# A change to a kernel

A Trainium2 kernel in raw Bass. Each change is traced through the code before it is run; then its result is given, and at the end why.

## The inputs

From the reference program:

~~~python
kernel_name = 'mk_xattn_seq_d2_seqx_r4_e4fad8'
~~~

The reference program's inputs, by name, type and shape:

~~~text
x: float32 [4, 512, 320]
ctx_2048: float32 [4, 512, 512]
fside_S_0: float32 [512]
L0_xattn_Wq: float32 [320, 320]
L0_xattn_Wk: float32 [320, 512]
L0_xattn_Wv: float32 [320, 512]
L0_xattn_Wk_ip: float32 [320, 512]
L0_xattn_Wv_ip: float32 [320, 512]
L0_xattn_Wo: float32 [320, 320]
L0_xattn_bo: float32 [320]
L1_xattn_W_q: float32 [320, 320]
L1_xattn_W_k: float32 [512, 320]
L1_xattn_W_v: float32 [512, 320]
L1_xattn_W_k_ip: float32 [512, 320]
L1_xattn_W_v_ip: float32 [512, 320]
L1_xattn_W_out: float32 [320, 320]
L1_xattn_b_out: float32 [320]
~~~

## The kernel

This version passes the check below. Parts that the changes do not touch are left out, as marked.

~~~python
from contextlib import ExitStack
import concourse.bass as bass
from concourse import mybir
ACT = mybir.ActivationFunctionType
ALU = mybir.AluOpType
AX = mybir.AxisListType
F32 = mybir.dt.float32
F32R = mybir.dt.float32r
P = 128
BATCH, S, C, E, T = 4, 512, 320, 512, 512
HEADS, D = 20, 16
TEXT0 = 77
IPN = 4
TEXT1 = T - IPN
SCALE = float(D) ** -0.5
SEM_SCALE = 0.5
EPS = 1e-12
SC = S // P
TB = T // P
EB = E // P
CB = [P, P, C - 2 * P]
CBN = len(CB)
PART = D
SCORE_ROWS = 3 * PART
FULL_ROWS = 2 * SCORE_ROWS
SHIFT_ROW = FULL_ROWS
SHIFT_ROWS = 2
ALL_ROWS = SHIFT_ROW + SHIFT_ROWS
SLOTS = 4
TURNS = HEADS // SLOTS
SLOT_LOADS = 2 * 16
ROW_PARTS = {"q": (0, 0, 1), "k": (0, 1, 0)}
STORES = CBN * 3 * 16
FIRST_LOADS = 2 * 3 * 16
HEAD_LOADS = FIRST_LOADS + (TURNS - 1) * SLOT_LOADS
V0W = 2 * (D + 1)
V0S = 2 * V0W
GA = T - P
GV = GA + D
GW = GV + D
GN = TEXT1 - P
OUT1 = 24
A1, V1, NA, NB = 0, IPN, IPN + D, IPN + D + 1
HO = IPN + 2 * D
SZW = IPN + 1
NEXT = (
# ... lines 47 to 51 left out
JOBS = (
# ... lines 53 to 63 left out
LATE = [("g", i) for i in range(TB)] + [("v1", t) for t in range(TB)] + [("ipn", 0), ("vip", 0)]
BETWEEN = [("v0t", 0)] + [("v0i", t) for t in range(TB)] + [("tr1", m) for m in range(CBN)] + [("y", m) for m in range(CBN)]
JOB = {(name, m): k for k, (name, m, _) in enumerate(JOBS)}
FIRST_NEXT = JOB["k0", 0]
FREED_BY = [e for _, _, e in JOBS]
BEFORE = {e: [x for _, _, x in NEXT].count(e) for e in "AD"}
PER_B = {e: FREED_BY.count(e) for e in "AD"}
HIGHS = ("k1", "q1", "k0", "q0")
FIRST = "first"
RING = 4
RING_NEXT = {("k0", 0): 2, ("k0", 1): 3, ("k0", 2): 0, ("q0", 0): 1, ("q0", 1): 2, ("q0", 2): 3}
RING_BEFORE = {("q0", 1): ("k0", 0), ("q0", 2): ("k0", 1)}
WEIGHTS = 16 * (4 + 6 + 2 * CBN + 1)
CREDIT = 8
CREDIT1 = 2 * CREDIT
def build(nc, xT, ctxT, mask, wq0, wk0, wv0, wki0, wvi0, wo0, bo0, wq1, wk1, wv1, wki1, wvi1, wo1, bo1, outT):
    with ExitStack() as ctx:
        def sb(name, shape, dt=F32):
            return ctx.enter_context(nc.sbuf_tensor(name, shape, dt))
        def sem(name):
            return ctx.enter_context(nc.semaphore(name))
        scratch = {n: nc.dram_tensor(f"parts_{n}", [3, HEADS, D, S], F32, kind="Internal").ap()
                   for n in ("k0", "q0", "k1", "q1")}
        vip_dram = nc.dram_tensor("vip_rows", [IPN, C], F32, kind="Internal").ap()
        w_small = {n: sb(f"w_{n}", [P, CBN, C]) for n in ("q0", "o0", "q1", "o1")}
        w_big = {n: sb(f"w_{n}", [P, EB, C]) for n in ("k0", "v0", "ki0", "vi0", "k1", "v1", "ki1", "vi1")}
        bias_o = [sb(f"bias_o{l}", [P, CBN]) for l in range(2)]
        mask_sb = sb("mask_sb", [P, SC])
        ctx_sb = sb("ctx_sb", [P, EB, T])
        x_sb = sb("x_sb", [P, CBN, S])
        x1_sb = sb("x1_sb", [P, CBN, S])
        ident = sb("ident", [P, P])
        ident_r = sb("ident_r", [P, P], F32R)
        ones = sb("ones", [P, 1])
        ip_rows = sb("ip_rows", [P, 1])
        v0_sb = sb("v0_sb", [P, 1 + TB, HEADS, D])
        v1_sb = sb("v1_sb", [P, TB, C])
        gram00 = [sb(f"gram00_{part}", [P, P], F32R) for part in ("high", "low")]
        gram = [sb(f"gram{p}", [P, TB, GW], F32R) for p in range(2)]
        gram_low = sb("gram_low", [P, TB, GA], F32R)
        ip_sq = sb("ip_sq", [P, EB, IPN])
        v0_slot = [sb(f"v0_slot{p}", [P, TB, V0S], F32R) for p in range(2)]
        vip = sb("vip", [IPN, C])
        vip_rep = sb("vip_rep", [P, IPN, C])
        q_slot = [sb(f"q_slot{i}", [ALL_ROWS, S], F32R) for i in range(SLOTS)]
        k_slot = [sb(f"k_slot{i}", [ALL_ROWS, T], F32R) for i in range(SLOTS)]
        row_max = [[sb(f"row_max{l}{p}", [P, SC, SHIFT_ROWS if l == 0 else 1], F32R) for p in range(2)] for l in range(2)]
        probsT = sb("probsT", [P, TB, S])
        probsT_high = [sb(f"probsT_high{p}", [P, TB, S], F32R) for p in range(2)]
        probsT_low = [sb(f"probsT_low{p}", [P, TB, S], F32R) for p in range(2)]
        probs = [sb(f"probs{p}", [P, SC, S]) for p in range(2)]
        half_high = sb("half_high", [P, SC, P], F32R)
        exp_bias = [sb(f"exp_bias{p}", [P, SC]) for p in range(2)]
        sz = [sb(f"sz{p}", [P, SC, SZW]) for p in range(2)]
        head_out = [sb(f"head_out{p}", [P, SC, HO + 2]) for p in range(2)]
        out_all = sb("out_all", [P, HEADS * SC * V0W])
        o0_all = out_all[:, :].rearrange("p (h c w) -> p h c w", h=HEADS, c=SC)
        o1_all = out_all[:, 0:HEADS * SC * OUT1].rearrange("p (h c w) -> p h c w", h=HEADS, c=SC)
        sz_all = sb("sz_all", [P, HEADS, SC, SZW])
        dump = sb("dump", [P, 16])
        ip_shift = probsT[0:1, 0, :]
        heads_out = probsT[:, :, 0:C]
        heads_outT = probs[0][:, 0:CBN, :]
        outT0 = [probs[0][0:V0S, p, :] for p in range(2)]
        nd = HEADS * SC
        stat = sb("stat", [P, nd, 8])
        root = sb("root", [P, nd + IPN])
        ip_norm2 = sb("ip_norm2", [P, IPN])
        rip = sb("rip", [P, IPN])
        fused = sb("fused", [P, nd, IPN])
        wide = [probs[i][:, :, :].rearrange("p c s -> p (c s)")[:, 0:nd * D].rearrange("p (n d) -> p n d", d=D)
                for i in range(2)]
        halves = {"k": [t[:, 0:CBN, :] for t in probsT_high], "q": [t[:, 0:CBN, :] for t in probsT_low]}
        parts = {n: halves[n[0]] for n in scratch}
        parts["q1"] = [x_sb[:, :, :].bitcast(F32R),
                       out_all[:, 0:CBN * S].rearrange("p (k s) -> p k s", k=CBN).bitcast(F32R)]
        ps_s = ctx.enter_context(nc.psum_tensor("ps_s", [P, 2, 512], F32))
        ps_t = ctx.enter_context(nc.psum_tensor("ps_t", [P, 2, 512], F32))
        ps_w = [ctx.enter_context(nc.psum_tensor(f"ps_w{i}", [P, 512], F32)) for i in range(2)]
        ps_b = ctx.enter_context(nc.psum_tensor("ps_b", [P, 512], F32))
        ps_m = ctx.enter_context(nc.psum_tensor("ps_m", [P, 512], F32))
        ring = [ps_s[:, 0, :], ps_s[:, 1, :], ps_t[:, 0, :], ps_t[:, 1, :]]
        late_ring = [ps_w[0][:, :], ps_w[1][:, :], ps_b[:, :]]
        late = {job: late_ring[i % len(late_ring)] for i, job in enumerate(LATE)}
        late.update({job: late_ring[i % len(late_ring)] for i, job in enumerate(BETWEEN)})
# ... lines 149 to 189 left out
        b_done, w_done = sem("b_done"), sem("w_done")
        zb_done, z_done = sem("zb_done"), sem("z_done")
        sz_moved, out_moved = sem("sz_moved"), sem("out_moved")
        def left_out(b, k):
            return b == BATCH - 1 if isinstance(b, int) and k > FIRST_NEXT else False
        def jobs_done(b, k):
            if b is FIRST:
                return k - FIRST_NEXT
            return len(JOBS) * b + k + (0 if left_out(b, k) else len(NEXT))
        def freed_value(b, e, k):
            if b is FIRST:
                return CREDIT + FREED_BY[FIRST_NEXT:k].count(e)
            return PER_B[e] * b + CREDIT + FREED_BY[:k].count(e) + (0 if left_out(b, k) else BEFORE[e])
        def wait_freed(eng, b, name, m):
            k = JOB[name, m]
            e = FREED_BY[k]
            eng.wait_ge(freed[e], freed_value(b, e, k + 1))
        def wait_job(eng, b, name, m):
            eng.wait_ge(job_done, jobs_done(b, JOB[name, m] + 1))
        def bank(name, m):
            if (name, m) in late:
                return late[name, m]
            return ring[RING_NEXT[name, m] if (name, m) in RING_NEXT else JOB[name, m] % RING]
        def run_batches(eng, batch):
            with eng.Fori(0, BATCH - 1) as b:
                batch(b, True)
            batch(BATCH - 1, False)
        def fill0(step, batch, b=FIRST):
            step(batch, -2, SLOTS - 2, -1, False, False, True, b)
            step(batch, -1, SLOTS - 1, -1, False, True, True, b)
        def run_heads0(step, eng, b):
            with eng.Fori(0, TURNS - 1) as turn:
                for k in range(SLOTS):
                    step(b, SLOTS * turn + k, k, turn, True, True, True)
            for k in range(SLOTS):
                step(b, HEADS - SLOTS + k, k, TURNS - 1, True, k < SLOTS - 1, k < SLOTS - 2)
        def run_heads(step, eng, b, after_first=None):
            step(b, -2, SLOTS - 2, -1, False, False, True)
            step(b, -1, SLOTS - 1, -1, False, True, True)
            if after_first:
                after_first()
            with eng.Fori(0, TURNS - 1) as turn:
                for k in range(SLOTS):
                    step(b, SLOTS * turn + k, k, turn, True, True, True)
            for k in range(SLOTS):
                step(b, HEADS - SLOTS + k, k, TURNS - 1, True, k < SLOTS - 1, k < SLOTS - 2)
        def load_ctx(eng, batch):
            eng.dma_start(ctx_sb[:, :, :], ctxT[batch, :, :].rearrange("(k p) t -> p k t", p=P)).then_inc(ctx_in, 16)
        def load_x(eng, batch):
            eng.dma_start(x_sb[:, 0:2, :], xT[batch, 0:2 * P, :].rearrange("(k p) s -> p k s", p=P)).then_inc(x_in, 16)
            eng.dma_start(x_sb[0:CB[2], 2, :], xT[batch, 2 * P:C, :]).then_inc(x_in, 16)
        block = ctx.enter_context(nc.Block())
        @block.sync
        def _(sp):
            def load_big(n, src, there):
                sp.dma_start(w_big[n][:, :, :], src.rearrange("(k p) n -> p k n", p=P)).then_inc(there, 16)
            def load_small(n, src, there):
                sp.dma_start(w_small[n][:, 0:2, :], src[0:2 * P, :].rearrange("(k p) n -> p k n", p=P)).then_inc(there, 16)
                sp.dma_start(w_small[n][0:CB[2], 2, :], src[2 * P:C, :]).then_inc(there, 16)
            sp.wait_ge(ip_shift_in, 1)
            for slot in k_slot:
                sp.dma_start(slot[ALL_ROWS - 1:ALL_ROWS, :].bitcast(F32), ip_shift[:, :]).then_inc(k_rows_in, 16)
            load_ctx(sp, 0)
            load_big("k0", wk0, weights0_in["k"])
# ... lines 254 to 262 left out
            for l, src in ((0, bo0), (1, bo1)):
                for m in range(CBN):
                    sp.dma_start(bias_o[l][0:CB[m], m:m + 1], src[m * P:m * P + CB[m], :]).then_inc(weights_in, 16)
            sp.dma_start(mask_sb[:, :], mask).then_inc(weights_in, 16)
            def store(name, m):
                for i, part in enumerate(ROW_PARTS[name[0]]):
                    dst = scratch[name][i, :, :, :].rearrange("h d s -> (h d) s")[P * m:P * m + CB[m], :]
                    sp.dma_start(dst, parts[name][part].bitcast(F32)[0:CB[m], m, :]).then_inc(stored[name], 16)
            def first_heads(l, name):
                for k in range(SLOTS):
                    slot = (q_slot if name[0] == "q" else k_slot)[k]
                    for i, part in enumerate(ROW_PARTS[name[0]]):
                        sp.dma_start(slot[PART * i:PART * i + PART, :].bitcast(F32),
                                     parts[name][part].bitcast(F32)[D * k:D * k + D, 0, :]).then_inc(slots_in[l][k], 16)
            def load_slots(b, l, n, k):
                used = HEADS * b + n - SLOTS + 1
                sp.wait_ge(pt_block[l], TB * used + CREDIT1)
                for slot, src in ((q_slot[k], scratch[f"q{l}"]), (k_slot[k], scratch[f"k{l}"])):
                    sp.dma_start(slot[0:SCORE_ROWS, :].bitcast(F32), src[:, n, :, :])\
                        .then_inc(slots_in[l][k], 16)
            def split_and_loaded(b, batch, l, names):
                for name in names:
                    for m in range(CBN):
                        wait_freed(sp, b, name, m)
                        sp.sem_inc(passed, 1)
                        if m == 0:
                            first_heads(l, name)
                        store(name, m)
                if l == 0 and b is not FIRST:
                    store_outputs(b)
                for name in names:
                    sp.wait_ge(stored[name], STORES * (batch + 1))
                sp.sem_inc(passed, 1)
                with sp.Fori(0, TURNS - 1) as turn:
                    for k in range(SLOTS):
                        load_slots(batch, l, SLOTS * turn + SLOTS + k, k)
            def store_outputs(b):
                for m in range(CBN):
                    wait_freed(sp, b, "y", m)
                    sp.sem_inc(passed, 1)
                    sp.dma_start(outT[b, m * P:m * P + CB[m], :], x1_sb[0:CB[m], m, :]).then_inc(y_out, 16)
            def repeat_ip_values(batch):
                sp.wait_ge(vip_stored, 16 * batch + 16)
                for i in range(IPN):
                    sp.dma_start(vip_rep[:, i, :], vip_dram[i:i + 1, :].to_broadcast([P, C])).then_inc(vip_rep_in, 16)
            split_and_loaded(FIRST, 0, 0, ("k0", "q0"))
            with sp.Fori(0, BATCH - 1) as b:
                split_and_loaded(b, b, 1, ("k1", "q1"))
                repeat_ip_values(b)
                split_and_loaded(b, b + 1, 0, ("k0", "q0"))
            split_and_loaded(BATCH - 1, BATCH - 1, 1, ("k1", "q1"))
            repeat_ip_values(BATCH - 1)
            store_outputs(BATCH - 1)
        @block.gpsimd
        def _(pool):
            nc.gpsimd.memset(ident[:, :], 0.0).then_inc(filled, 1)
            nc.gpsimd.memset(ones[:, :], 1.0).then_inc(filled, 1)
            nc.gpsimd.memset(out_all[:, 0:1], 0.0).then_inc(out_moved, CREDIT)
            nc.gpsimd.memset(out_all[:, 1:2], 0.0).then_inc(low_last, CREDIT)
            pool.wait_ge(filled, 2)
            nc.gpsimd.affine_select(out=ident[:, :], in_=ident[:, :], compare_op=ALU.not_equal, fill=1.0, base=0,
                                    pattern=[[-1, P]], channel_multiplier=1).then_inc(built, 1)
            def step0(b, n, k, turn, use, transposed, scores, last=FIRST):
                par = k % 2
                if scores:
                    pool.wait_ge(oT_moved, HEADS * b + n + 1 + CREDIT) if use else None
                    pool.sem_inc(passed, 1)
                    pieces = [(slice(0, 1), slice(0, D), v0_sb[:, 0:1, n + 2, :]),
# ... lines 331 to 341 left out
                if transposed:
                    pool.wait_ge(pt_block[0], TB * (HEADS * b + n + 1) + TB + CREDIT1)
                    nc.gpsimd.tensor_tensor(probsT_low[1 - par][:, TB - 1, :], probsT[:, TB - 1, :],
                                            probsT_high[1 - par][:, TB - 1, :].bitcast(F32), ALU.subtract).then_inc(low_last, 1)
            def values_of(b, head, par):
                src = v1_sb[:, :, :].rearrange("p t (h d) -> p t h d", d=D)[:, :, head, :]
                nc.gpsimd.tensor_copy(gram[par][:, :, GA:GV], src).then_inc(v_high, 1)
                pool.wait_ge(v_high, HEADS * b + head + 1)
                pool.sem_inc(passed, 1)
                nc.gpsimd.tensor_tensor(gram[par][:, :, GV:GW], src, gram[par][:, :, GA:GV].bitcast(F32), ALU.subtract)\
                    .then_inc(v_in, 1)
# ... lines 353 to 355 left out
                def less_half_high(of, head):
                    pool.wait_ge(half_high_in, head + 1)
                    pool.sem_inc(passed, 1)
                    nc.gpsimd.tensor_tensor(probs[of][:, :, 0:P], probs[of][:, :, 0:P], half_high[:, :, :].bitcast(F32),
                                            ALU.subtract).then_inc(less_half, 1)
# ... lines 361 to 386 left out
            fill0(step0, 0)
            def batch(b, ahead):
                run_heads0(step0, pool, b)
                def gram_ready():
                    pool.wait_ge(stored["q1"], STORES * (b + 1))
                    wait_freed(pool, b, "v1", TB - 1)
                    pool.sem_inc(passed, 1)
                    values_of(b, 0, 0)
                    wait_freed(pool, b, "g", TB - 1)
                    pool.sem_inc(passed, 1)
                    for i in range(TB):
                        lo = P * max(i, 1) - P
                        nc.gpsimd.tensor_copy(gram[1][:, i, lo:GA], gram[0][:, i, lo:GA])
                    values_of(b, 1, 1)
                run_heads(step1, pool, b, gram_ready)
                if ahead:
                    wait_freed(pool, b, "v0i", TB - 1)
                    pool.sem_inc(passed, 1)
                    fill0(step0, b + 1, b)
            run_batches(pool, batch)
        @block.scalar
        def _(act):
            act.wait_ge(built, 1)
            nc.scalar.activation(ident_r[:, :], ident[:, :], ACT.Copy).then_inc(ident_r_in, 1)
            for i, s in enumerate((freed["A"], oT_moved, p_chunk, pt_block[0], pt_block[1])):
                nc.scalar.activation(dump[:, i:i + 1], ident[:, 0:1], ACT.Copy).then_inc(s, CREDIT1 if s in pt_block else CREDIT)
            act.wait_ge(dve_consts_in, 1)
            def high(b, name, m):
                wait_job(act, b, name, m)
                nc.scalar.activation(parts[name][0][0:CB[m], m, :], bank(name, m)[0:CB[m], :],
                                     ACT.Copy).then_inc(high_in, 1)
            def shift(b, l, n, k):
                act.wait_ge(maxT_done[l], HEADS * b + n + 2)
                nc.scalar.activation(q_slot[(k + 1) % SLOTS][SHIFT_ROW:ALL_ROWS, :], ps_m[0:SHIFT_ROWS, :], ACT.Copy)\
                    .then_inc(shift_in[l], 1)
            def expT(b, l, n, par, t):
                g = HEADS * b + n
                act.wait_ge(st_block[l], TB * (g + 1) + t + 1)
                nc.scalar.activation(probsT_high[1 - par][:, t, :], ps_t[:, t % 2, :], ACT.Exp, scale=SCALE)
                if l == 1:
                    act.wait_ge(low_block[1], TB * g + t + 1 + CREDIT)
                elif t < TB - 1:
                    act.wait_ge(low_block[0], (TB - 1) * g + t + 1 + CREDIT)
                else:
                    act.wait_ge(low_last, g + 1 + CREDIT)
                nc.scalar.activation(probsT[:, t, :], ps_t[:, t % 2, :], ACT.Exp, scale=SCALE).then_inc(pt_block[l], 1)
            def step0(b, n, k, turn, use, transposed, scores, last=FIRST):
                par = k % 2
                if transposed and not use:
                    act.wait_ge(stored["k0"], STORES * (b + 1))
                if transposed:
                    expT(b, 0, n, par, 0)
# ... lines 439 to 448 left out
            def step1(b, n, k, turn, use, transposed, scores):
                par = k % 2
                g = HEADS * b + n
                def exps(c):
                    act.wait_ge(z_done, SC * g + c + 1 + CREDIT) if use else None
                    act.wait_ge(bias_in, SC * (g + 2) + c + 1)
                    nc.scalar.activation(probs[par][:, c, 0:TEXT1], ps_s[:, c % 2, 0:TEXT1], ACT.Exp,
                                         bias=exp_bias[par][:, c:c + 1], scale=SCALE,
                                         accum_out=sz[par][:, c, IPN:IPN + 1]).then_inc(p_chunk, 1)
                def half_rounded(of, head):
                    act.wait_ge(p_chunk, SC * (head + 1) + CREDIT)
                    act.wait_ge(less_half, head)
                    nc.scalar.activation(half_high[:, :, :], probs[of][:, :, 0:P], ACT.Copy, scale=0.5).then_inc(half_high_in, 1)
                first, second = not use and not transposed, not use and transposed
                if transposed:
                    shift(b, 1, n, k)
                if second:
                    gram_rows(b, 2)
                    act.wait_ge(stored["k1"], STORES * (b + 1))
                for c in range(SC):
                    if transposed:
# ... lines 470 to 487 left out
            def v0_text(b):
                wait_job(act, b, "v0t", 0)
                nc.scalar.activation(v0_sb[0:TEXT0, 0, :, :],
                                     bank("v0t", 0)[0:TEXT0, 0:C].rearrange("p (h d) -> p h d", d=D),
                                     ACT.Copy).then_inc(freed["A"], 1)
            def v0_ip(b, t):
                wait_job(act, b, "v0i", t)
                nc.scalar.activation(v0_sb[:, 1 + t, :, :],
                                     bank("v0i", t)[:, 0:C].rearrange("p (h d) -> p h d", d=D),
                                     ACT.Copy, scale=ip_rows[:, :] if t == 0 else 1.0).then_inc(freed["A"], 1)
            def gram_rows(b, i):
                wait_job(act, b, "g", i)
                src = bank("g", i)
                diag = P if i < TB - 1 else P - IPN
                dst = gram00[0][:, :] if i == 0 else gram[0][:, i, P * (i - 1):P * (i - 1) + diag]
                nc.scalar.activation(dst, src[:, 0:diag], ACT.Copy, scale=2.0 if i == 0 else 1.0)
                nc.scalar.activation(gram[0][:, i, P * i - P + diag:GA], src[:, diag:T - P * i], ACT.Copy, scale=2.0)\
                    .then_inc(gram_high, 1)
            def v1_rows(b, t):
                wait_job(act, b, "v1", t)
                nc.scalar.activation(v1_sb[:, t, :], bank("v1", t)[:, 0:C], ACT.Copy).then_inc(freed["A"], 1)
            def move_transposed(b, name):
                for m in range(CBN):
                    wait_job(act, b, name, m)
                    nc.scalar.activation(heads_outT[0:CB[m], m, :], bank(name, m)[0:CB[m], :], ACT.Copy).then_inc(freed["A"], 1)
            def highs(b, name):
                for m in range(CBN):
                    high(b, name, m)
            def batch(b, ahead):
                run_heads0(step0, act, b)
                highs(b, "k1")
                move_transposed(b, "tr0")
                highs(b, "q1")
                def context_done():
                    wait_freed(act, b, "vip", 0)
                    act.dma_start(vip_dram, vip[:, :]).then_inc(vip_stored, 16)
                    if ahead:
                        act.wait_ge(stored["q1"], STORES * (b + 1))
                        load_ctx(act, b + 1)
                        load_x(act, b + 1)
                run_heads(step1, act, b, context_done)
                if ahead:
                    high(b, "k0", 0)
                act.wait_ge(ask_root, b + 1)
                nc.scalar.activation(root[:, :], root[:, :], ACT.Sqrt).then_inc(root_in, 1)
                if ahead:
                    high(b, "k0", 1)
                    high(b, "k0", 2)
                act.wait_ge(ask_exp, b + 1)
                nc.scalar.activation(fused[:, :, :], fused[:, :, :], ACT.Exp).then_inc(exp_in, 1)
                if ahead:
                    highs(b, "q0")
                    v0_text(b)
                    for t in range(TB):
                        v0_ip(b, t)
                move_transposed(b, "tr1")
                if ahead:
                    fill0(step0, b + 1, b)
# ... lines 546 to 551 left out
            run_batches(act, batch)
            act.wait_ge(y_out, 16 * CBN * BATCH + 16)
        @block.vector
        def _(dve):
            for i, s in enumerate((freed["D"], max_half, max_chunk, z_done, zb_done, o_moved, low_block[0], low_block[1])):
                nc.vector.memset(stat[:, i, 0:1], 0.0).then_inc(s, CREDIT)
            nc.vector.memset(stat[:, 9, 0:1], 0.0).then_inc(y_out, 16)
            zero = [t[:, :] for t in q_slot + k_slot] + [t[:, :, :] for t in row_max[0] + row_max[1] + v0_slot]
            for t in zero:
# ... lines 561 to 581 left out
            CHAIN_B = 26
            def link(b, ins):
                links[0] += 1
                ins.then_inc(chain, 1)
                dve.wait_ge(chain, CHAIN_B * b + links[0] + CHAIN0)
            def low(b, name, m):
                wait_job(dve, b, name, m)
                k = HIGHS.index(name) * CBN + m
                dve.wait_ge(high_in, k - 2 * CBN + 1 if b is FIRST else 4 * CBN * b + 2 * CBN + k + 1)
                nc.vector.tensor_tensor(parts[name][1][0:CB[m], m, :], bank(name, m)[0:CB[m], :],
                                        parts[name][0][0:CB[m], m, :].bitcast(F32), ALU.subtract).then_inc(freed["D"], 1)
            def lowT(b, l, n, par, t):
                dve.wait_ge(pt_block[l], TB * (HEADS * b + n + 1) + t + 1 + CREDIT1)
                nc.vector.tensor_tensor(probsT_low[1 - par][:, t, :], probsT[:, t, :], probsT_high[1 - par][:, t, :].bitcast(F32),
                                        ALU.subtract).then_inc(low_block[l], 1)
            def output(b, m):
                wait_job(dve, b, "y", m)
                nc.vector.scalar_tensor_tensor(out=x1_sb[0:CB[m], m, :], in0=bank("y", m)[0:CB[m], :],
                                               scalar=bias_o[1][0:CB[m], m:m + 1], in1=x1_sb[0:CB[m], m, :],
                                               op0=ALU.add, op1=ALU.add).then_inc(freed["D"], 1)
            def step0(b, n, k, turn, use, transposed, scores, last=FIRST):
                par = k % 2
                outputs = transposed and not use and last is not FIRST
                def maxima(half):
                    cs = slice(2 * half, 2 * half + 2)
                    dve.wait_ge(s_half, 2 * (HEADS * b + n + 2) + half + 1)
                    nc.vector.tensor_reduce(out=row_max[0][par][:, cs, 0:1], in_=ps_s[:, :, 0:TEXT0], axis=AX.X, op=ALU.max)
                    nc.vector.tensor_reduce(out=row_max[0][par][:, cs, SHIFT_ROWS - 1:SHIFT_ROWS], in_=ps_s[:, :, TEXT0:T],
                                            axis=AX.X, op=ALU.max).then_inc(max_half, 1)
# ... lines 611 to 614 left out
                if transposed and not use:
                    dve.wait_ge(stored["q0"], STORES * (b + 1))
                if transposed:
                    lowT(b, 0, n, par, 0)
# ... lines 619 to 626 left out
                if use:
                    dve.wait_ge(o_done, HEADS * b + n + 1)
                    nc.vector.tensor_reduce(out=o0_all[:, n, :, :],
                                            in_=ps_b[:, 0:SC * V0S].rearrange("p (c a w) -> p c w a", c=SC, a=2),
                                            axis=AX.X, op=ALU.add).then_inc(o_moved, 1)
                if transposed:
                    lowT(b, 0, n, par, 2)
            def step1(b, n, k, turn, use, transposed, scores):
                par = k % 2
                g = HEADS * b + n
                def maxima(c):
                    if c == 0:
                        dve.wait_ge(sz_moved, g + 1) if use else None
                    dve.wait_ge(s_chunk, SC * (g + 2) + c + 1)
                    nc.vector.tensor_copy(sz[par][:, c, 0:IPN], ps_s[:, c % 2, TEXT1:T])
                    nc.vector.tensor_reduce(out=row_max[1][par][:, c, 0:1], in_=ps_s[:, c % 2, 0:TEXT1], axis=AX.X,
                                            op=ALU.max).then_inc(max_chunk, 1)
                out = head_out[par]
                if use:
                    dve.wait_ge(b_done, g + 1)
                    dve.wait_ge(less_half, g + 1)
                    dve.wait_ge(out_moved, g - 1 + CREDIT)
                    for c in range(SC):
                        last = nc.vector.tensor_tensor_reduce(out=probs[par][:, c, 0:P], in0=ps_b[:, P * c:P * c + P],
                                                              in1=probs[par][:, c, 0:P], scale=1.0, scalar=0.0,
                                                              op0=ALU.mult, op1=ALU.add, accum_out=out[:, c, HO + 1:HO + 2])
                    last.then_inc(zb_done, 1)
                def products_used(c):
                    dve.wait_ge(w_done, SC * g + c + 1)
                    nc.vector.tensor_copy(out[:, c, 0:HO], ps_w[c % 2][:, GN:GW])
                    nc.vector.tensor_tensor_reduce(out=probs[par][:, c, P:TEXT1], in0=ps_w[c % 2][:, 0:GN],
                                                   in1=probs[par][:, c, P:TEXT1], scale=1.0, scalar=0.0,
                                                   op0=ALU.mult, op1=ALU.add, accum_out=out[:, c, HO:HO + 1]).then_inc(z_done, 1)
                first, second = not use and not transposed, not use and transposed
                if second:
                    gram_lows(b, 2)
                for c in range(SC):
                    if use and c < 3:
                        products_used(c)
                    if scores:
                        maxima(c)
                    if first and c % 2 == 1:
                        gram_lows(b, c // 2)
                    if use and c == 3:
                        products_used(c)
                    if transposed:
                        lowT(b, 1, n, par, c)
                    if second and c == 0:
                        gram_lows(b, 3)
                if second:
                    ip_context(b)
            def gram_lows(b, i):
                wait_job(dve, b, "g", i)
                dve.wait_ge(gram_high, TB * b + i + 1)
                src = bank("g", i)
                diag = P if i < TB - 1 else P - IPN
                if i == 0:
                    nc.vector.scalar_tensor_tensor(out=gram00[1][:, :], in0=src[:, 0:P], scalar=2.0, in1=gram00[0][:, :].bitcast(F32),
                                                   op0=ALU.mult, op1=ALU.subtract)
                else:
                    cols = slice(P * (i - 1), P * (i - 1) + diag)
                    nc.vector.tensor_tensor(gram_low[:, i, cols], src[:, 0:diag], gram[0][:, i, cols].bitcast(F32), ALU.subtract)
                cols = slice(P * i - P + diag, GA)
                nc.vector.scalar_tensor_tensor(out=gram_low[:, i, cols], in0=src[:, diag:T - P * i], scalar=2.0,
                                               in1=gram[0][:, i, cols].bitcast(F32), op0=ALU.mult, op1=ALU.subtract)\
                    .then_inc(freed["D"], 1)
            def ip_context(b):
                wait_job(dve, b, "ipn", 0)
                nc.vector.tensor_copy(ip_norm2[:, :], bank("ipn", 0)[:, 0:IPN]).then_inc(freed["D"], 1)
                wait_job(dve, b, "vip", 0)
                nc.vector.tensor_copy(vip[:, :], bank("vip", 0)[0:IPN, 0:C]).then_inc(freed["D"], 1)
            def lows(b, name):
                for m in range(CBN):
                    low(b, name, m)
            def batch(b, ahead):
                links[0] = 0
                run_heads0(step0, dve, b)
                dve.wait_ge(o_moved, HEADS * (b + 1) + CREDIT)
                o0 = out_all[:, :].rearrange("p (n w) -> p n w", w=V0W)
                zr = stat[:, :, 0:2]
                link(b, nc.vector.reciprocal(zr, o0.rearrange("p n (a w) -> p n a w", a=2)[:, :, :, D]))
                nc.vector.tensor_tensor(wide[0], o0[:, :, 0:D], stat[:, :, 0:1].to_broadcast([P, nd, D]), ALU.mult)
                link(b, nc.vector.tensor_tensor(wide[1], o0[:, :, D + 1:2 * D + 1], stat[:, :, 1:2].to_broadcast([P, nd, D]), ALU.mult))
                by_head = heads_out[:, :, :].rearrange("p c (h d) -> p h c d", d=D)
                w4 = [w.rearrange("p (h c) d -> p h c d", c=SC) for w in wide]
                nc.vector.tensor_tensor(by_head, w4[0], w4[1], ALU.add).then_inc(heads_ready, 1)
                lows(b, "k1")
                dve.wait_ge(ctx_in, 16 * b + 16)
# ... lines 715 to 717 left out
                for m in range(CBN):
                    wait_job(dve, b, "x1", m)
                    nc.vector.scalar_tensor_tensor(out=x1_sb[0:CB[m], m, :], in0=bank("x1", m)[0:CB[m], :],
                                                   scalar=bias_o[0][0:CB[m], m:m + 1], in1=x_sb[0:CB[m], m, :],
                                                   op0=ALU.add, op1=ALU.add).then_inc(freed["D"], 1)
                lows(b, "q1")
                run_heads(step1, dve, b)
# ... lines 725 to 765 left out
                for i in range(IPN):
# ... lines 767 to 773 left out
                    if i < IPN - 1:
                        link(b, nc.vector.tensor_tensor(wide[0], wide[0], wide[1], ALU.add))
                nc.vector.tensor_tensor(by_head, w4[0], w4[1], ALU.add).then_inc(heads_ready, 1)
                assert links[0] <= CHAIN_B, links[0]
                while links[0] < CHAIN_B:
# ... lines 779 to 789 left out
        def _(pe):
# ... lines 791 to 793 left out
            pe.wait_ge(k_rows_in, 16 * SLOTS)
            def mm(out, lhsT, rhs, start, stop):
                return nc.tensor.matmul(out, lhsT, rhs, start=start, stop=stop)
            def free_bank(b, name, m):
# ... lines 798 to 812 left out
            def over_e(out, lhs, rhs):
                for e in range(EB):
                    last = mm(out, lhs(e), rhs(e), e == 0, e == EB - 1)
                return last
            def over_c(out, w, m, src):
                for e in range(CBN):
                    last = mm(out, w[0:CB[e], e, m * P:m * P + CB[m]], src[0:CB[e], e, :], e == 0, e == CBN - 1)
                return last
            def scores_chunk(slot, c, out):
                return mm(out, q_slot[slot][0:FULL_ROWS, P * c:P * c + P], k_slot[slot][0:FULL_ROWS, :], True, True)
            def scoresT_block(slot, t, out):
                return mm(out, k_slot[slot][:, P * t:P * t + P], q_slot[slot][:, :], True, True)
            def scoresT_of(l, g, k, t):
                if t == 0:
                    pe.wait_ge(shift_in[l], g + 2)
                pe.wait_ge(pt_block[l], TB * (g + 1) + t - 1 + CREDIT1)
                scoresT_block((k + 1) % SLOTS, t, ps_t[:, t % 2, :]).then_inc(st_block[l], 1)
            def wait_slot(b, l, n, k, turn):
                pe.wait_ge(slots_in[l][(k + 2) % SLOTS], HEAD_LOADS * b + FIRST_LOADS + SLOT_LOADS * (turn + (k + 2) // SLOTS))
            def head_maxT(l, par):
                for c in range(SC):
                    rows = row_max[l][par][:, c, :]
                    last = mm(ps_m[0:SHIFT_ROWS, P * c:P * c + P], rows if l == 0 else rows.to_broadcast([P, SHIFT_ROWS]),
                              ident_r[:, :], True, True)
                last.then_inc(maxT_done[l], 1)
# ... lines 838 to 840 left out
                def scores_half(half):
                    if half == 0:
                        wait_slot(b, 0, n, k, turn)
                    pe.wait_ge(max_half, 2 * (g + 2) + half + CREDIT)
                    for i in range(2):
                        last = scores_chunk((k + 2) % SLOTS, 2 * half + i, ps_s[:, i, :])
                    last.then_inc(s_half, 1)
                def values_high(t):
                    pe.wait_ge(pt_block[0], TB * g + t + 1 + CREDIT1)
                    mm(ps_w[par][0:V0S, :], v0_slot[par][:, t, :], probsT_high[par][:, t, :], t == 0, False)
                def values_low(t):
                    if t < TB - 1:
                        pe.wait_ge(low_block[0], (TB - 1) * g + t + 1 + CREDIT)
                    else:
                        pe.wait_ge(low_last, g + 1 + CREDIT)
                    return mm(ps_w[par][0:V0S, :], v0_slot[par][:, t, :], probsT_low[par][:, t, :], False, t == TB - 1)
# ... lines 857 to 905 left out
            def step1(b, n, k, turn, use, transposed, scores):
# ... lines 907 to 909 left out
                def gram_product(c):
                    pe.wait_ge(z_done, SC * g + c - 1 + CREDIT)
                    out, cols = ps_w[c % 2], slice(P * c, P * c + P)
                    for t in range(TB):
                        rows, lo = key_rows[t], P * max(t, 1) - P
                        high = probsT_high[par][0:rows, t, cols]
                        mm(out[:, lo:GW], high, gram[par][0:rows, t, lo:GW], t == 0, False)
                        mm(out[:, lo:GA], high, gram_low[0:rows, t, lo:GA], False, False)
                    for t in range(TB):
                        rows, lo = key_rows[t], P * max(t, 1) - P
                        if c == 0:
                            pe.wait_ge(low_block[1], TB * g + t + 1 + CREDIT)
                        last = mm(out[:, lo:GV], probsT_low[par][0:rows, t, cols], gram[par][0:rows, t, lo:GV], False, t == TB - 1)
                    last.then_inc(w_done, 1)
                def scores_of(c):
                    if c == 0:
                        wait_slot(b, 1, n, k, turn)
                    pe.wait_ge(p_chunk, SC * (g + 2) + c - 1 + CREDIT)
                    scores_chunk((k + 2) % SLOTS, c, ps_s[:, c % 2, :]).then_inc(s_chunk, 1)
                first, second = not use and not transposed, not use and transposed
                if use:
                    pe.wait_ge(pt_block[1], TB * g + 1 + CREDIT1)
                    pe.wait_ge(zb_done, g + CREDIT)
                    for c in range(SC):
                        for part in range(2):
                            last = mm(ps_b[:, P * c:P * c + P], probsT_high[par][:, 0, P * c:P * c + P], gram00[part][:, :],
                                      part == 0, part == 1)
                    last.then_inc(b_done, 1)
                if transposed:
                    pe.wait_ge(max_chunk, SC * (g + 2) + CREDIT)
                    head_maxT(1, 1 - par)
                if second:
                    gram_of_context(b, 2)
                if use:
                    pe.wait_ge(pt_block[1], TB * (g + 1) + CREDIT1)
                    pe.wait_ge(v_in, g + 1)
                    gram_product(0)
                if transposed:
                    scoresT_of(1, g, k, 0)
                if scores:
# ... lines 950 to 952 left out
                    by_keys(b, "v1", "v1", 0)
                if use:
                    gram_product(1)
                if transposed:
                    scoresT_of(1, g, k, 1)
                if scores:
                    scores_of(1)
                if first:
                    gram_of_context(b, 0)
                if second:
                    by_keys(b, "v1", "v1", 1)
                if use:
                    gram_product(2)
                if transposed:
                    scoresT_of(1, g, k, 2)
                if scores:
                    scores_of(2)
                if second:
                    by_keys(b, "v1", "v1", 2)
                if transposed:
                    scoresT_of(1, g, k, 3)
                if scores:
                    scores_of(3)
                if first:
                    gram_of_context(b, 1)
# ... lines 978 to 982 left out
            def ip_context(b):
                pe.wait_ge(ip_sq_in, b + 1)
                over_e(free_bank(b, "ipn", 0)[:, 0:IPN], lambda e: ones[:, :].to_broadcast([P, P]), lambda e: ip_sq[:, e, :]).then_inc(job_done, 1)
                over_e(free_bank(b, "vip", 0)[0:IPN, 0:C], lambda e: ctx_sb[:, e, TEXT1:T], lambda e: w_big["vi1"][:, e, :])\
                    .then_inc(job_done, 1)
            def keys(b, name, split, text):
                for m in range(CBN):
                    out, cols = free_bank(b, name, m), slice(m * P, m * P + CB[m])
                    over_e(out[0:CB[m], 0:text], lambda e: w_big[name][:, e, cols], lambda e: ctx_sb[:, e, 0:text])
                    over_e(out[0:CB[m], text:T], lambda e: w_big[split][:, e, cols], lambda e: ctx_sb[:, e, text:T])\
                        .then_inc(job_done, 1)
            def by_channels(b, name, w, src, ms=range(CBN)):
                for m in ms:
                    over_c(free_bank(b, name, m)[0:CB[m], :], w_small[w], m, src).then_inc(job_done, 1)
            def by_keys(b, name, w, t):
                over_e(free_bank(b, name, t)[:, 0:C], lambda e: ctx_sb[:, e, P * t:P * t + P],
                       lambda e: w_big[w][:, e, :]).then_inc(job_done, 1)
            def gram_of_context(b, i):
                over_e(free_bank(b, "g", i)[:, 0:T - P * i], lambda e: ctx_sb[:, e, P * i:P * i + P],
                       lambda e: ctx_sb[:, e, P * i:T]).then_inc(job_done, 1)
            def queries_keys0(b, batch):
                pe.wait_ge(ctx_in, 16 * batch + 16)
                if b is FIRST:
                    pe.wait_ge(weights0_in["k"], 32)
                keys(b, "k0", "ki0", TEXT0)
                pe.wait_ge(x_in, 32 * batch + 32)
                if b is FIRST:
                    pe.wait_ge(weights0_in["q"], 32)
                by_channels(b, "q0", "q0", x_sb)
            def values0(b):
                if b is FIRST:
                    pe.wait_ge(weights0_in["v"], 32)
                over_e(free_bank(b, "v0t", 0)[0:TEXT0, 0:C], lambda e: ctx_sb[:, e, 0:TEXT0],
                       lambda e: w_big["v0"][:, e, :]).then_inc(job_done, 1)
                for t in range(TB):
                    by_keys(b, "v0i", "vi0", t)
            def transposed_heads(b, name, l):
                pe.wait_ge(heads_ready, 2 * b + l + 1)
                for m in range(CBN):
                    out = free_bank(b, name, m)
                    pe.sem_inc(passed, 1)
                    for c in range(SC):
                        last = nc.tensor.transpose(out[0:CB[m], P * c:P * c + P], heads_out[:, c, P * m:P * m + CB[m]],
                                                   ident[:, :])
                    last.then_inc(job_done, 1)
            def batch(b, ahead):
                run_heads0(step0, pe, b)
                keys(b, "k1", "ki1", TEXT1)
                transposed_heads(b, "tr0", 0)
                wait_freed(pe, b, "tr0", CBN - 1)
                by_channels(b, "x1", "o0", heads_outT)
                wait_freed(pe, b, "x1", CBN - 1)
                by_channels(b, "q1", "q1", x1_sb)
                def before_use():
                    wait_freed(pe, b, "vip", 0)
                    pe.sem_inc(passed, 1)
                run_heads(step1, pe, b, before_use)
                if ahead:
                    queries_keys0(b, b + 1)
                pe.wait_ge(z_done, SC * HEADS * (b + 1) + CREDIT)
                pe.wait_ge(zb_done, HEADS * (b + 1) + CREDIT)
                if ahead:
                    fill0(step0, b + 1, b)
                    wait_freed(pe, b, "y", CBN - 1)
                else:
                    transposed_heads(b, "tr1", 1)
                    wait_freed(pe, b, "tr1", CBN - 1)
                    by_channels(b, "y", "o1", heads_outT)
            queries_keys0(FIRST, 0)
            fill0(step0, 0)
            pe.wait_ge(weights_in, WEIGHTS)
            run_batches(pe, batch)
def kernel(x, ctx_2048, fside_S_0, L0_xattn_Wq, L0_xattn_Wk, L0_xattn_Wv, L0_xattn_Wk_ip, L0_xattn_Wv_ip, L0_xattn_Wo,
           L0_xattn_bo, L1_xattn_W_q, L1_xattn_W_k, L1_xattn_W_v, L1_xattn_W_k_ip, L1_xattn_W_v_ip, L1_xattn_W_out,
           L1_xattn_b_out):
    import numpy as np
    import concourse.bacc as bacc
    from concourse.bass_utils import run_bass_kernel_spmd
    given = {
# ... lines 1062 to 1081 left out
    for name, a in given.items():
        a = np.ascontiguousarray(a)
        arrays[f"in_{name}"] = a
        args.append(nc.dram_tensor(f"in_{name}", a.shape, mybir.dt.from_np(a.dtype), kind="ExternalInput").ap())
    out = nc.dram_tensor("outT", [BATCH, C, S], F32, kind="ExternalOutput").ap()
# ... lines 1087 to 1090 left out
~~~

## The check

Each version is built for the chip and then run in the instruction-level simulator with its race detector on. The run must end, and the outputs must be finite and agree with the reference within bounds. A version can fail by a data race, a semaphore race, a deadlock, NaN or inf, wrong values, a read of memory that it has not written, or a refusal by the build. The simulator fills memory that was never written with NaN and refuses most reads of bytes that still belong to an earlier tile.

## Change 1, to the kernel above

~~~diff
--- before.py
+++ after.py
@@ -98,7 +98,8 @@
         ip_rows = sb("ip_rows", [P, 1])
         v0_sb = sb("v0_sb", [P, 1 + TB, HEADS, D])
         v1_sb = sb("v1_sb", [P, TB, C])
-        gram00 = [sb(f"gram00_{part}", [P, P], F32R) for part in ("high", "low")]
+        gram00 = sb("gram00", [P, 2, P], F32R)
+        weighed = sb("weighed", [P, 2, P])
         gram = [sb(f"gram{p}", [P, TB, GW], F32R) for p in range(2)]
         gram_low = sb("gram_low", [P, TB, GA], F32R)
         ip_sq = sb("ip_sq", [P, EB, IPN])
@@ -211,9 +212,8 @@
                 return late[name, m]
             return ring[RING_NEXT[name, m] if (name, m) in RING_NEXT else JOB[name, m] % RING]
         def run_batches(eng, batch):
-            with eng.Fori(0, BATCH - 1) as b:
-                batch(b, True)
-            batch(BATCH - 1, False)
+            for b in range(BATCH):
+                batch(b, b < BATCH - 1)
         def fill0(step, batch, b=FIRST):
             step(batch, -2, SLOTS - 2, -1, False, False, True, b)
             step(batch, -1, SLOTS - 1, -1, False, True, True, b)
@@ -306,13 +306,13 @@
                 for i in range(IPN):
                     sp.dma_start(vip_rep[:, i, :], vip_dram[i:i + 1, :].to_broadcast([P, C])).then_inc(vip_rep_in, 16)
             split_and_loaded(FIRST, 0, 0, ("k0", "q0"))
-            with sp.Fori(0, BATCH - 1) as b:
+            for b in range(BATCH):
                 split_and_loaded(b, b, 1, ("k1", "q1"))
                 repeat_ip_values(b)
-                split_and_loaded(b, b + 1, 0, ("k0", "q0"))
-            split_and_loaded(BATCH - 1, BATCH - 1, 1, ("k1", "q1"))
-            repeat_ip_values(BATCH - 1)
-            store_outputs(BATCH - 1)
+                if b < BATCH - 1:
+                    split_and_loaded(b, b + 1, 0, ("k0", "q0"))
+                else:
+                    store_outputs(b)
         @block.gpsimd
         def _(pool):
             nc.gpsimd.memset(ident[:, :], 0.0).then_inc(filled, 1)
@@ -499,7 +499,7 @@
                 wait_job(act, b, "g", i)
                 src = bank("g", i)
                 diag = P if i < TB - 1 else P - IPN
-                dst = gram00[0][:, :] if i == 0 else gram[0][:, i, P * (i - 1):P * (i - 1) + diag]
+                dst = gram00[:, 0, :] if i == 0 else gram[0][:, i, P * (i - 1):P * (i - 1) + diag]
                 nc.scalar.activation(dst, src[:, 0:diag], ACT.Copy, scale=2.0 if i == 0 else 1.0)
                 nc.scalar.activation(gram[0][:, i, P * i - P + diag:GA], src[:, diag:T - P * i], ACT.Copy, scale=2.0)\
                     .then_inc(gram_high, 1)
@@ -642,15 +642,20 @@
                     nc.vector.tensor_reduce(out=row_max[1][par][:, c, 0:1], in_=ps_s[:, c % 2, 0:TEXT1], axis=AX.X,
                                             op=ALU.max).then_inc(max_chunk, 1)
                 out = head_out[par]
-                if use:
-                    dve.wait_ge(b_done, g + 1)
+                def first_block_used(pair):
+                    dve.wait_ge(b_done, 2 * g + pair + 1)
+                    for i in range(2):
+                        c = 2 * pair + i
+                        last = nc.vector.tensor_tensor_reduce(out=weighed[:, :, :],
+                                                              in0=ps_b[:, 2 * P * i:2 * P * i + 2 * P].rearrange("p (a k) -> p a k", a=2),
+                                                              in1=probs[par][:, c, 0:P].unsqueeze(1).to_broadcast([P, 2, P]),
+                                                              scale=1.0, scalar=0.0, op0=ALU.mult, op1=ALU.add,
+                                                              accum_out=out[:, c, HO + 1:HO + 2])
+                    last.then_inc(zb_done, 1)
+                if use:
                     dve.wait_ge(less_half, g + 1)
                     dve.wait_ge(out_moved, g - 1 + CREDIT)
-                    for c in range(SC):
-                        last = nc.vector.tensor_tensor_reduce(out=probs[par][:, c, 0:P], in0=ps_b[:, P * c:P * c + P],
-                                                              in1=probs[par][:, c, 0:P], scale=1.0, scalar=0.0,
-                                                              op0=ALU.mult, op1=ALU.add, accum_out=out[:, c, HO + 1:HO + 2])
-                    last.then_inc(zb_done, 1)
+                    first_block_used(0)
                 def products_used(c):
                     dve.wait_ge(w_done, SC * g + c + 1)
                     nc.vector.tensor_copy(out[:, c, 0:HO], ps_w[c % 2][:, GN:GW])
@@ -661,6 +666,8 @@
                 if second:
                     gram_lows(b, 2)
                 for c in range(SC):
+                    if use and c == 2:
+                        first_block_used(1)
                     if use and c < 3:
                         products_used(c)
                     if scores:
@@ -681,7 +688,7 @@
                 src = bank("g", i)
                 diag = P if i < TB - 1 else P - IPN
                 if i == 0:
-                    nc.vector.scalar_tensor_tensor(out=gram00[1][:, :], in0=src[:, 0:P], scalar=2.0, in1=gram00[0][:, :].bitcast(F32),
+                    nc.vector.scalar_tensor_tensor(out=gram00[:, 1, :], in0=src[:, 0:P], scalar=2.0, in1=gram00[:, 0, :].bitcast(F32),
                                                    op0=ALU.mult, op1=ALU.subtract)
                 else:
                     cols = slice(P * (i - 1), P * (i - 1) + diag)
@@ -927,14 +934,16 @@
                     pe.wait_ge(p_chunk, SC * (g + 2) + c - 1 + CREDIT)
                     scores_chunk((k + 2) % SLOTS, c, ps_s[:, c % 2, :]).then_inc(s_chunk, 1)
                 first, second = not use and not transposed, not use and transposed
+                def first_block(pair):
+                    pe.wait_ge(zb_done, 2 * g + pair - 1 + CREDIT)
+                    for i in range(2):
+                        c = 2 * pair + i
+                        last = mm(ps_b[:, 2 * P * i:2 * P * i + 2 * P], probsT_high[par][:, 0, P * c:P * c + P],
+                                  gram00[:, :, :].rearrange("p a k -> p (a k)"), True, True)
+                    last.then_inc(b_done, 1)
                 if use:
                     pe.wait_ge(pt_block[1], TB * g + 1 + CREDIT1)
-                    pe.wait_ge(zb_done, g + CREDIT)
-                    for c in range(SC):
-                        for part in range(2):
-                            last = mm(ps_b[:, P * c:P * c + P], probsT_high[par][:, 0, P * c:P * c + P], gram00[part][:, :],
-                                      part == 0, part == 1)
-                    last.then_inc(b_done, 1)
+                    first_block(0)
                 if transposed:
                     pe.wait_ge(max_chunk, SC * (g + 2) + CREDIT)
                     head_maxT(1, 1 - par)
@@ -962,6 +971,7 @@
                 if second:
                     by_keys(b, "v1", "v1", 1)
                 if use:
+                    first_block(1)
                     gram_product(2)
                 if transposed:
                     scoresT_of(1, g, k, 2)
@@ -1040,7 +1050,7 @@
                 if ahead:
                     queries_keys0(b, b + 1)
                 pe.wait_ge(z_done, SC * HEADS * (b + 1) + CREDIT)
-                pe.wait_ge(zb_done, HEADS * (b + 1) + CREDIT)
+                pe.wait_ge(zb_done, 2 * HEADS * (b + 1) + CREDIT)
                 if ahead:
                     fill0(step0, b + 1, b)
                     wait_freed(pe, b, "y", CBN - 1)
~~~

### Trace

1. Diff in order.
 - `gram00` becomes one F32R tensor [P, 2, P]; `weighed` [P, 2, P] fp32 is new.
 - `run_batches` and the sync batch loop become Python loops over b = 0..3.
 - `gram_rows` writes `gram00[:, 0, :]`.
 - DVE step1: `first_block_used(pair)` reads `ps_b` in 256-column pieces, writes `weighed` and column HO+1, waits `b_done`, and increments `zb_done` twice per head. Pair 1 moves to c == 2.
 - `gram_lows` writes `gram00[:, 1, :]`.
 - PE step1: `first_block(pair)` writes `ps_b`, waits `zb_done`, increments `b_done`. Pair 0 comes first, pair 1 just before `gram_product(2)`.
 - The end-of-batch wait on `zb_done` goes to 2 * HEADS * (b + 1) + CREDIT.

2. Tensors. `gram00` holds 2*128*4 = 1024 bytes per partition, the same as the two old tensors. `weighed` adds 1024 bytes. Growth is small. Readers of `gram00` are the matmuls and, for the high half, DVE's `gram_lows` behind its `gram_high` wait; the two halves are written by ACT (`gram00[:, 0, :]`) and DVE (`gram00[:, 1, :]`) under the new name, and `before_use` waits for the job "vip", whose DVE release follows all `gram_lows`. The first read is covered.

3. Unrolled loops. Does `left_out(b, k)` change with integer b? For b = 0, 1, 2 it gives `b == BATCH - 1`, False, as the loop register gave; for b = 3 it gives what the old final call gave. The sync program for b = 3 runs split, repeat, then `store_outputs(3)`, as before. `b is FIRST` is unaffected. The instruction order is the same.

4. Operands. Each new matmul has a moving operand of 2*128 = 256 columns and an output of 256 fp32 columns: i = 0 takes columns 0:256 and i = 1 takes 256:512, inside one 2 KiB bank. Both use start=True, stop=True. The second start clears only written-bits, not data, and nothing accumulates later onto the first, so that is harmless. The product is f·high in the first 128 columns and f·low in the next 128; DVE multiplies both by the same `probs` block and sums, so the arithmetic equals the old sum of both parts. The DVE op has one PSUM input and one SBUF input, which is legal, and `weighed` is SBUF. The output of `weighed` is never read. Successive ops write it on DVE with no wait between; the Trainium skill says a next DVE op that is held back starts after the pipe empties, but warns about read-after-write only, and no read of `weighed` exists.

5. Counts. `zb_done` starts at 8 from the `memset ... then_inc(s, CREDIT)` and gains 1 per pair. `b_done` starts at 0. Pair p = 2g + pair. DVE waits `b_done >= p + 1`: for g = 0, 1 then 2; for g = 1, 3 then 4; for g = 79, 159 then 160. These match the PE increments. The end wait for b = 0 is 40 + 8 = 48, which is 20 heads times 2 plus 8. No shortfall, so no hang from the counts.

6. Bank reuse. Does PE's wait make the previous pair read before the overwrite? `ps_b` is [P, 512] fp32, one bank, and both pairs use `ps_b[:, 2 * P * i:2 * P * i + 2 * P]` with i = 0, 1, so every pair fills the same 512 columns. There is one buffer, not two. Safe reuse by pair p needs `zb_done >= p + 8`. The code waits `2 * g + pair - 1 + CREDIT`, which is p + 7.
 - g = 0, pair 0: waits 7; value is 8, nothing earlier to protect.
 - g = 0, pair 1: waits 8, already met by the initial credit, although pair 0 has not been read.
 - g = 40, pair 1: waits 88, met when 80 pairs (heads 0..39) are read; pair 80 need not be.
 - g = 79, pair 1: waits 166, met by 158 pairs; pair 158 is unprotected.
 The old wait was `zb_done, g + CREDIT`, which covered every previous head.

7. Does some other PE wait between `first_block(0)` and `first_block(1)` order it after `first_block_used(0)` of the same head? In PE order:
 - `max_chunk >= SC*(g+2) + CREDIT`: the maxima of head g+1, made in the previous step.
 - `pt_block[1]`, TB*(g+1): blocks of head g, previous step. `v_in`, g+1: from the pool's copies for head g.
 - `gram_product(0)`: `z_done` 4g-1+8, and `low_block[1]` up to 4g+4: head g's lows, previous step.
 - `scoresT_of` 0: `shift_in` g+2, which depends on `maxT_done`, hence on PE and ACT. ACT reaches that shift after the previous step's exps, whose `z_done` wait concerns head g-1.
 - `scores_of(0)`: `p_chunk` 4(g+2)-1+8.
 - `gram_product(1)`: `z_done` 4g+8, the last chunk of head g-1.
 - `scoresT_of` 1: `pt_block` TB*(g+1), previous step.
 - `scores_of(1)`: `p_chunk` 4(g+2)+8, all chunks through head g+1, previous step.
 The first PE wait that needs `products_used(0)`, which DVE issues after `first_block_used(0)`, is that of `gram_product(2)`, with `z_done` 4g+1+8. It stands after `first_block(1)` in the code: "first_block(1)" then "gram_product(2)". So it does not help. step1 lines 907-909 and 950-952 are left out; the second group opens under `if scores:` and stands before a `by_keys` of the fills, and the first precedes the functions. Nothing printed orders them.

8. The consequence on the DVE side. DVE waits `less_half >= g+1` and `out_moved`, and then `b_done` in `first_block_used(0)`, so DVE can still be before or inside its reads of columns 0:512 when PE starts pair 1. A PE write and a DVE read of the same bank and quadrants are then unordered. The Trainium skill says such overlap raises a collision and returns wrong data.

9. The other edge, pair 0 of head g against pair 1 of head g-1: the wait is 2g-1+8, one short again. The printed tail waits (`scores_of(3)`: exps of chunk 1 of head g+1) stop at maxima(1), and DVE issues `first_block_used(1)` after that, at c == 2. The `gram_product(3)` place is in left-out lines, and its wait, `z_done` 4(g-1)+2+8, would reach only `products_used(1)`. This edge looks open too.

10. Weighing. Counts do not hang, operands look legal, and the arithmetic agrees. The one-short wait on a single bank leaves pair 1's matmuls unordered against DVE's reads of pair 0 from the first used head on. A race detector should report that before any output comparison; wrong values would be the secondary sign. The forecast is a data race on `ps_b`.

Verdict before the run: it fails with a data race (chance of passing: 4 in 100).

### Result

The version was refused by the build.

~~~text
AssertionError: ran out of SBUF while allocating tensor fused (dt.float32[128, 80, 4]); need 1280B, have 304B (base=229040, top=229344)
  line 1097, in kernel: build(nc, *args, out)
  line 134, in build: fused = sb("fused", [P, nd, IPN])
  line 82, in sb: return ctx.enter_context(nc.sbuf_tensor(name, shape, dt))
~~~

## Trying a fix

The message is an SBUF overflow: `fused` needs 80 * 4 * 4 = 1280 bytes per partition and 304 remain, so 976 are missing. Replacing the two `gram00` parts by one tensor is neutral, at 1024 bytes each way. The added `weighed`, 2 * 128 * 4 = 1024 bytes, set the failure off; without it 1328 bytes remain. A repair can give the unread products existing space. Chunks 1 and 2 of `v0_sb` suit: the printed layer 0 code finishes with them before layer 1, and `v0_ip` later rewrites all their partitions. One chunk for each `i` also separates successive outputs. Behind the refusal stands the fault of trace steps 6 to 9: all pairs share `ps_b`, so pair p needs `zb_done` at p + CREDIT, while `first_block` waits for one less. Both are mended.

~~~diff
--- before.py
+++ after.py
@@ -100,5 +100,4 @@
         v1_sb = sb("v1_sb", [P, TB, C])
         gram00 = sb("gram00", [P, 2, P], F32R)
-        weighed = sb("weighed", [P, 2, P])
         gram = [sb(f"gram{p}", [P, TB, GW], F32R) for p in range(2)]
         gram_low = sb("gram_low", [P, TB, GA], F32R)
@@ -647,5 +646,6 @@
                     for i in range(2):
                         c = 2 * pair + i
-                        last = nc.vector.tensor_tensor_reduce(out=weighed[:, :, :],
+                        weighed = v0_sb[:, 1 + i, :, :].rearrange("p h d -> p (h d)")[:, 0:2 * P].rearrange("p (a k) -> p a k", a=2)
+                        last = nc.vector.tensor_tensor_reduce(out=weighed,
                                                               in0=ps_b[:, 2 * P * i:2 * P * i + 2 * P].rearrange("p (a k) -> p a k", a=2),
                                                               in1=probs[par][:, c, 0:P].unsqueeze(1).to_broadcast([P, 2, P]),
@@ -936,5 +936,5 @@
                 first, second = not use and not transposed, not use and transposed
                 def first_block(pair):
-                    pe.wait_ge(zb_done, 2 * g + pair - 1 + CREDIT)
+                    pe.wait_ge(zb_done, 2 * g + pair + CREDIT)
                     for i in range(2):
                         c = 2 * pair + i
~~~

The allocation should fit, with at most 48 bytes left. The stricter wait orders every overwrite of `ps_b` after both reads of the preceding pair. It adds no cycle: `gram_product(2)` already waits for `products_used(0)`, which follows `first_block_used(0)`. ACT writes `v0_sb` again only after `ask_exp`. The remaining risks are the broadcast operand of the new reduction and a left-out wait that still counts one `zb_done` per head. A pass is more likely than not. Chance of passing: 73 in 100.

The patched version passed the check.

The check confirms that the patched version fits and shows no reported race; it was not run on a chip. The smaller tensor set cures the refusal. The `zb_done` hunk was not run alone, so the run does not show whether the old wait would have been reported. The patch gives up no part of the change, and its stricter wait adds only the order that the single bank needs. That no left-out line uses chunks 1 and 2 of `v0_sb` during layer 1 rests on the pass.

## Why change 1 failed

The rule comes from the build's message: each SBUF tensor must fit in what the earlier ones leave. Before the change the printed `sb` tensors through `fused` added up to 212544 B per partition, unrounded. The Trainium skill's SBUF page leaves about 208 KiB, 212992 B, after the 16 KiB descriptor scratch, so that small margin was all that protected the build.

On a chip. The build refuses this version, so no program exists and nothing reaches a chip.

The trace in hindsight. Step 2 went wrong: "`weighed` adds 1024 bytes. Growth is small." It assumed free space without forming a total. Every shape up to `fused` is printed, and the sum before the change leaves only a few hundred bytes even before rounding. Step 10 then weighed the race first, although allocation precedes any run.

The race of steps 6 to 9 is a separate fault, which the refusal kept from being run. The patched version does not have it: its wait is `2 * g + pair + CREDIT`.

Step 4 let the two back-to-back writes of one `weighed` pass because nothing reads them, which settles no write order. The patched version gives each `i` its own chunk of `v0_sb`; whether the single buffer would be reported was not run.

To carry over. When a change adds an SBUF tensor to a kernel with dozens of them, add the printed shapes in bytes per partition against 224 KiB less the 16 KiB scratch before judging any ordering; here 1024 B was too much. When two pairs share one PSUM bank, the writer's wait must count every earlier pair as read, unless another wait already orders the write after those reads.
